# A change to a kernel

A Trainium2 kernel in raw Bass. Each change is traced through the code before it is run; then its result is given, and at the end why.

## The inputs

From the reference program:

~~~python
kernel_name = 'mk_vit_tower_cls_d1_tok_img256_r4_d1f86f'
~~~

The reference program's inputs, by name, type and shape:

~~~text
x: float32 [64, 64, 64, 1]
cls_tok: float32 [1, 1, 64]
L0_tok_p_w: float32 [3, 32]
L0_tok_p_b: float32 [32]
L0_tok_fw1: float32 [4, 32, 32, 12, 12, 2]
L0_tok_fw2: float32 [4, 32, 32, 12, 12, 2]
L0_tok_w_w: float32 [4, 32, 32]
L0_tok_w_b: float32 [4, 32]
L0_tok_bn_g: float32 [4, 32]
L0_tok_bn_b: float32 [4, 32]
L0_tok_q_w: float32 [32, 1]
L0_tok_q_b: float32 [1]
L0_attn_kln_weight: float32 [8, 1, 8]
L0_attn_kln_bias: float32 [8, 1, 8]
L0_attn_vln_weight: float32 [8, 1, 8]
L0_attn_vln_bias: float32 [8, 1, 8]
L0_ffn_router_w: float32 [8, 64]
L0_ffn_w1: float32 [8, 64, 64]
L0_ffn_b1: float32 [8, 64]
L0_ffn_w2: float32 [8, 64, 64]
L0_ffn_b2: float32 [8, 64]
~~~

## The kernel

This version passes the check below. Parts that the changes do not touch are left out, as marked.

~~~python
import numpy as np
import concourse.bass as bass
from concourse import mybir
from contextlib import ExitStack
BATCH, SIDE, CHANNELS, LAYERS = 64, 64, 32, 4
KX_HALF, KY = 12, 12
KX = 2 * KX_HALF
KYH = KY // 2
POSITIONS = SIDE * SIDE
SAMPLES = BATCH * POSITIONS
QUAD = 4
QUADS = BATCH // QUAD
FEATURE_ROWS = 3
PASSES = LAYERS - 1
# ... lines 15 to 19 left out
TOKENS = SIDE + 1
LN_EPS = 1e-5
SLOTS = BATCH // 2 + 1
GRID_LINE = np.linspace(0.0, 1.0, SIDE, dtype=np.float32)
GRID_SPREAD = float(np.mean((GRID_LINE.astype(np.float64) - 0.5) ** 2))
def transform_tables():
    kx = np.concatenate([np.arange(KX_HALF), [-KX_HALF], -np.arange(1, KX_HALF)]).astype(np.float64)
    ky = np.arange(KY, dtype=np.float64)
    pos = np.arange(SIDE, dtype=np.float64)
    ang = 2 * np.pi * np.outer(pos, ky) / SIDE
    fy = np.zeros((2, QUAD, 32, 2, KY, QUAD))
    for half in range(2):
        for j in range(QUAD):
            fy[half, j, :, 0, :, j] = np.cos(ang[half * 32:half * 32 + 32])
            fy[half, j, :, 1, :, j] = -np.sin(ang[half * 32:half * 32 + 32])
    fy = fy.reshape(2, 128, 96).transpose(1, 0, 2)
    fyt = np.zeros((QUAD, 32, 2, 32))
    for half in range(2):
        fyt[:, :, half, 0:KY] = np.cos(ang[half * 32:half * 32 + 32])
        fyt[:, :, half, KY:2 * KY] = -np.sin(ang[half * 32:half * 32 + 32])
    ang = 2 * np.pi * np.outer(pos, kx) / SIDE
    fx = np.zeros((2, SIDE, 2, KX))
    fx[0, :, 0], fx[1, :, 0] = np.cos(ang), np.sin(ang)
    fx[0, :, 1], fx[1, :, 1] = -np.sin(ang), np.cos(ang)
    fx2 = np.zeros((2, 4, 16, 2, 2, 2, 2, KX))
    for tile in range(4):
        for i in range(16):
            h, bb = tile // 2, tile % 2
            g, xx = i // 4, i % 4
            for layout, x in ((0, 16 * tile + i), (1, 16 * g + 8 * h + 4 * bb + xx)):
                for s in range(2):
                    fx2[layout, tile, i, s, :, s] = fx[:, x]
    fx2 = fx2.reshape(2, 128, 192).transpose(1, 0, 2)
    order = (np.arange(4)[:, None] + 4 * np.arange(16)[None, :]).reshape(-1)
    ang = 2 * np.pi * np.outer(kx, pos[order]) / SIDE
    ix = np.zeros((2, KX, 2, SIDE))
    ix[0, :, 0], ix[1, :, 0] = np.cos(ang), -np.sin(ang)
    ix[0, :, 1], ix[1, :, 1] = np.sin(ang), np.cos(ang)
    ix2 = np.zeros((128, 128))
# ... lines 59 to 69 stand in the diff
    grids[1] = GRID_LINE[None, :]
    p = np.arange(128)
    ident = np.eye(128, dtype=np.float32)
    average = (p[:, None] % 32 == p[None, :] % 32).astype(np.float32) / QUAD
    image_of = (p[:, None] // 32 == np.arange(32)[None, :]).astype(np.float32)
    split_rows = (p[:, None] % 64 == np.arange(32)[None, :]).astype(np.float32)
    head = np.arange(64) // HEAD_DIM
    heads = (head[:, None] == head[None, :]).astype(np.float32) / np.float32(TOKENS)
    heads = np.concatenate([heads, heads])
    sign = np.zeros((128, 1), np.float32)
    sign[0:32], sign[32:64] = 0.5, -0.5
    real = (p < 32).astype(np.float32)[:, None]
    ones = np.ones((128, 1), np.float32)
    line = np.tile(GRID_LINE - np.float32(0.5), (128, 1))
    picks = np.tile(np.repeat(np.eye(EXPERTS, dtype=np.float32), 64, axis=1), (3, 1))
    falling = np.tile(np.arange(EXPERTS, 0, -1, dtype=np.float32), (128, 1))
    return (grids.reshape(FEATURE_ROWS, POSITIONS),
            np.ascontiguousarray(np.concatenate([ident, average, image_of, heads, falling, split_rows, sign, real,
                                                 ones, line], axis=1)), picks)
def tower_kernel(nc, images, p_rows, p_cols, mode_w, conv_w, conv_t, layer_cols, q_cols, cls_tok, head_rows,
                 router_t, w1_t, b1_cols, w2_rows, b2_rows, fy_d, fx_d, fyt_d, fx2_d, ix_d, iy_d, grids_d, masks_d,
# ... lines 91 to 97 left out
    dram = lambda name, shape: nc.dram_tensor(name, shape, fp32, kind="Internal").ap()
    maps_d = dram("maps", [PASSES, QUADS, 128, POSITIONS])
    mixed_d = dram("mixed_modes", [2 * KX, KYH, CHANNELS, 2 * BATCH])
    half_d = dram("half_inverse", [KY * 2, 4, 16, BATCH * CHANNELS])
    proj_d = dram("projected_modes", [4, KY * KX_HALF * BATCH])
    line_d = dram("projected_half", [KY * 2, 4, 16, BATCH])
    tok_d = dram("token_maps", [BATCH, 8, 512])
    ctx = ExitStack()
    with ctx:
        def sem(name):
            return ctx.enter_context(nc.semaphore(name))
        def sems(name, n=2):
            return [sem(f"{name}{i}") for i in range(n)]
# ... lines 111 to 117 left out
        ps = ctx.enter_context(nc.psum_tensor("ps", [128, 8, 512], fp32))
        view = lambda at, n: arena[:, at:at + n]
        A_MODES = 0
        A_RING = A_MODES + BATCH * KY * KX_HALF
# ... lines 122 to 137 left out
        gtile = [t.rearrange("p (x n) -> p x n", x=16) for t in xhalf]
# ... lines 139 to 141 left out
        last_modes = view(A_G, KY * 768).rearrange("p (y n) -> p y n", y=KY)
# ... lines 143 to 145 left out
        spect = view(A_G, 576)
        expand = view(A_G + 576, BATCH * CHANNELS)
        expconv = view(A_G + 576 + BATCH * CHANNELS, BATCH // 2 * CHANNELS)
        first_stage = [view(at, 8 * 576).rearrange("p (q n) -> p q n", q=8) for at in (A_STAGE, A_OUT)]
        feats = [inputs_r[:, u * POSITIONS:(u + 1) * POSITIONS] for u in range(2)]
        exphigh, explow = small_r[:, 0:1024], small_r[:, 1024:2048]
        packed = view(A_RING, 2560)
        kx_last = view(A_RING + 2560, 768)
        x_last = view(A_RING, 768)
        g_last = view(A_RING + 3328, 1024).rearrange("p (x b) -> p x b", x=16)
        lines = view(A_RING, 2048)
        stream = [*h_out, *h_in, view(A_MODES, POSITIONS), view(A_MODES + POSITIONS, POSITIONS)]
        top = [A_SMALL]
        def take(n):
            top[0] += n
            return view(top[0] - n, n)
        fy = take(192).rearrange("p (h n) -> p h n", h=2)
        fx = take(48)
# ... lines 164 to 170 stand in the diff
        head_mask, falling, split_rows = masks[:, 288:352], masks[:, 352:360], masks[:, 360:392]
        sign, real, ones, line = masks[:, 392:393], masks[:, 393:394], masks[:, 394:395], masks[:, 395:459]
        conv_all = take(128 * (LAYERS + 1))
        wbd = [conv_all[:, 128 * l:128 * l + 128] for l in range(LAYERS)]
        wbd_t = conv_all[:, 128 * LAYERS:]
        lcols = [take(3) for _ in range(LAYERS)]
        qcols = take(2)
        p0, prow = take(32), take(32)
        pcol = take(4)
        prt = take(128)
        p0c, prc = take(32), take(32)
        sums_x2 = take(64)
        sums_oo, sums_ox = take(KY), take(KY)
        weighed = take(KY)
        gam = take(3)
        gam_all = take(6)
        by_x, by_y, junk_x, junk_y = (take(64) for _ in range(4))
        first_row, junk_row = take(64), take(64)
        cols2 = take(2)
        (x2_sum, m_sum, pair_sum, zero_sum, r1, r2, r3, mean, var, root, inv, t2, t4, qp, q4, qbias, eps_col,
         skip_sum, square_sum, unused, f1, f2, f3, f4) = (take(1) for _ in range(24))
        scale = [take(1) for _ in range(LAYERS)]
        shift = [take(1) for _ in range(LAYERS)]
        placed = take(124)
        mode_q = take(32)
        hrows = take(256)
# ... lines 197 to 199 left out
        layer_in = sem("layer_in")
        tables_in, late_in, zeroed, grids_in = sem("tables_in"), sem("late_in"), sem("zeroed"), sem("grids_in")
        img_turned, part_full, spect_full = sem("img_turned"), sem("part_full"), sem("spect_full")
        part_a, part_v, spect_a, spect_v = sem("part_a"), sem("part_v"), sem("spect_a"), sem("spect_v")
        exp_ready, prt_ready, prod_full, conv_exp = sem("exp_ready"), sem("prt_ready"), sem("prod_full"), sem("conv_exp")
        exp_high, exp_low = sem("exp_high"), sem("exp_low")
        squared, gam_ready, gam_full, gam_read = sem("squared"), sem("gam_ready"), sem("gam_full"), sem("gam_read")
        spread_full_0, spread_ev_0 = sem("first_full"), sems("first_ev")
        first_st = sem("first_st")
        f_in, f_high, f_low = sems("f_in"), sem("f_high"), sem("f_low")
        modes_st = sems("modes_st")
        w_in, signed = sems("w_in", RING), sem("signed")
        mix_full, mix_ev, mix_sq = sem("mix_full"), sem("mix_ev"), sem("mix_sq")
        x2_full, x2_ev = sem("x2_full"), sem("x2_ev")
        mix_st, kx_in = sems("mix_st"), sems("kx_in")
        ix_full, ix_ev, ix_st, ix_head = sem("ix_full"), sems("ix_ev"), sems("ix_st"), sem("ix_head")
        cols_ready, cols_full, var_ready, root_ready = (sem("cols_ready"), sem("cols_full"), sem("var_ready"),
                                                        sem("root_ready"))
        norm_ready = sem("norm_ready")
        ld = [sems("ld_a"), sems("ld_b")]
        g_in = sems("g_in")
        map_st = sems("map_st")
        a_full, a_free = sems("a_full"), sems("a_free")
        h_turned, y_full, y_turned = sem("h_turned"), sem("y_full"), sem("y_turned")
        xs_full, xs_ev = sem("xs_full"), sem("xs_ev")
        q_ready, q_full, q_read = sem("q_ready"), sem("q_full"), sem("q_read")
        z_ready = sem("z_ready")
        pm_full, pm_ev, pm_st = sem("pm_full"), sem("pm_ev"), sem("pm_st")
        kl_in, xl_full, xl_ev, xl_st, gl_in = sem("kl_in"), sem("xl_full"), sem("xl_ev"), sem("xl_st"), sem("gl_in")
        stream_in, fin_full = sems("stream_in", 6), sem("fin_full")
        bank_full, bank_ev, line_st = sem("bank_full"), sem("bank_ev"), sem("line_st")
        vchain = sem("vchain")
        COLS = SLOTS * DIM
        MAPS = (BATCH // 2) * DIM
        TCOLS = SLOTS * 128
        as_slots = lambda t: t.rearrange("p (s d) -> p s d", d=DIM)
        as_heads = lambda t: t.rearrange("p (g d) -> p g d", d=HEAD_DIM)
        top[0] = A_P
        h0, n1, dev, sq, kk, vk, hsum = (take(COLS) for _ in range(7))
        pick = take(256).bitcast(bf16)
        b2p = [take(DIM // 2).bitcast(bf16) for _ in range(3)]
        assert top[0] <= A_SMALL
        top[0] = 0
        n1t = take(TCOLS)
        hid = [n1t] + [take(TCOLS) for _ in range(EXPERTS // 2 - 1)]
        combt = take(TCOLS // 2).bitcast(bf16)
# ... lines 246 to 266 left out
        tok_in, cls_in = sem("tok_in"), sem("cls_in")
        ln_sum, ln_root = sem("ln_sum"), sem("ln_root")
        n1_ready, kv_ready = sem("n1_ready"), sem("kv_ready")
        n2_ready = sem("n2_ready")
        job_full = sems("job_full")
        job_ev = sems("job_ev")
        n2_high = sem("n2_high")
        parted = sem("parted")
        exp_out = sem("exp_out")
        spread_full, spread_ev = sem("spread_full"), sem("spread_ev")
        split_ready = sem("split_ready")
        out_ready = sem("out_ready")
        stored = sem("stored")
# ... lines 280 to 299 left out
        def sync_late_constants(sp):
            for i in range(2):
                rows = slice(64 * i, 64 * i + 64)
                sp.dma_start(router[rows], router_t).then_inc(tok_in, 16)
                sp.dma_start(w1[rows].rearrange("p (e f) -> p e f", e=EXPERTS), w1_t).then_inc(tok_in, 16)
# ... lines 305 to 324 left out
        def spans(a, n):
            return slice(a, a + n), slice(HEADS * a, HEADS * (a + n))
# ... lines 327 to 336 left out
        def scalar_tokens(act):
            def evac(k, dst, rows, width):
                wait_full(act, k)
                src = ps[0:rows, bank(k):bank(k) + 4, :].rearrange("p b n -> p (b n)")[:, 0:width]
# ... lines 341 to 355 left out
            def gelu(p):
                for i, (at, n) in enumerate(PARTS):
# ... lines 358 to 368 left out
        def tensor_tokens(pe):
            def begin(k):
                pe.wait_ge(job_ev[k % 2], k // 2)
            def cols(k, rows, width):
                return ps[rows, bank(k):bank(k) + 4, :].rearrange("p b n -> p (b n)")[:, 0:width]
            def turn(k, tiles, source, rows):
                begin(k)
                for i, t in enumerate(tiles):
                    last = nc.tensor.transpose(cols(k, rows, 2048)[:, 128 * i:128 * i + 128], source[:, t, :],
# ... lines 378 to 380 left out
            low, high = slice(0, 64), slice(64, 128)
# ... lines 382 to 384 left out
            for k, tiles in zip((J_N1T, J_N1T2, J_N1C), groups):
                turn(k, tiles, as_slots(n1), low)
# ... lines 387 to 391 left out
            for e, k in ((0, J_KV), (1, J_KV2)):
                begin(k)
                rows = slice(64 * e, 64 * e + 64)
                for t in range(BATCH // 2):
                    last = nc.tensor.matmul(cols(k, low, 2048)[:, 64 * t:64 * t + 64], k3[rows, t, :],
                                            v3[rows, t, :], start=True, stop=True)
                last.then_inc(job_full[k % 2], 1)
            for k, tiles in ((J_ATT, groups[0]), (J_ATT2, groups[1])):
                for e in range(2):
# ... lines 401 to 403 left out
                    for i, t in enumerate(tiles):
                        last = nc.tensor.matmul(cols(k, slice(64 * e, 64 * e + 64), 2048)[:, 64 * i:64 * i + 64],
# ... lines 406 to 419 left out
            for i, (k, tiles) in enumerate(zip((J_N2T, J_N2T2, J_N2C), groups)):
                pe.wait_ge(n2_ready, i + 1)
                begin(k)
                for j, t in enumerate(tiles):
                    for rows in (low, high):
                        last = nc.tensor.matmul(cols(k, rows, 2048)[:, 128 * j:128 * j + 128], as_slots(n2)[:, t, :],
# ... lines 426 to 431 left out
            for t in range(SLOTS):
                for i, part in enumerate((rth, rtl)):
                    last = nc.tensor.matmul(cols(J_LOG, slice(0, 128), 264)[:, 8 * t:8 * t + 8],
                                            n2r[:, 128 * t:128 * t + 128], part, start=(i == 0), stop=(i == 1))
            last.then_inc(job_full[J_LOG % 2], 1)
            def up(p):
                for i, (at, n) in enumerate(PARTS):
                    k = J_UP + 3 * p + i
                    begin(k)
                    for j, part in enumerate((w1h, w1l)):
# ... lines 442 to 449 left out
            for i, tiles in enumerate(groups):
                turn(J_CT + i, tiles, comb3, slice(0, 24))
            for i in range(3):
                wait_evacuated(pe, J_CT + i)
            def second_layer(k, step, c, width, parts, first, last_one):
                weights, tokens = step
                for i, (at, n) in enumerate(parts):
# ... lines 457 to 464 left out
            for p in range(EXPERTS // 2):
                for j, (at, n) in enumerate(SPREAD):
# ... lines 467 to 475 left out
                    if j < 4:
                        if p == 0:
                            for i, bias in enumerate(biases):
# ... lines 479 to 486 left out
            for i, step in enumerate(biases + experts):
# ... lines 488 to 490 left out
            for c in range(16):
                last = nc.tensor.transpose(cols(J_OUT + 2, slice(0, 128), 2048)[:, 128 * c:128 * c + 128],
# ... lines 493 to 495 left out
            nc.tensor.transpose(cols(J_OUT + 3, slice(0, 128), 64), outt[0:64, 2048:2176], ident[0:64, 0:64])\
                .then_inc(job_full[(J_OUT + 3) % 2], 1)
        def vector_first_norms(dve, link, a, n, k):
            sl, hd = spans(a, n)
            at = slice(DIM * a, DIM * (a + n))
# ... lines 501 to 532 left out
        def vector_chain(dve, links):
# ... lines 534 to 537 left out
            for i, (a, n) in enumerate(NORMED):
# ... lines 539 to 544 left out
            dve.wait_ge(fin_full, QUADS)
# ... lines 546 to 561 left out
            def last_norm(i, a, n):
                x3, d3, q3 = (as_slots(t)[:, a:a + n, :] for t in (h1, dev, sq))
                at = slice(DIM * a, DIM * (a + n))
# ... lines 565 to 589 left out
            for i, (k, (at, n)) in enumerate(zip((J_N2T, J_N2T2, J_N2C), PARTS)):
# ... lines 591 to 643 left out
            for p in range(EXPERTS // 2):
                for j, (at, n) in enumerate(SPREAD):
# ... lines 646 to 654 left out
            for i in range(2):
                here = slice(1024 * i, 1024 * i + 1024)
# ... lines 657 to 661 left out
        def layout(l):
            return l % 2
        SETS = {}
        order = []
        for q in range(QUADS + 1):
            for h in range(2):
                if q < QUADS:
# ... lines 669 to 671 left out
        for i, key in enumerate(order):
# ... lines 673 to 676 left out
        def quad_of(l, q):
            return QUADS * l + q
        def slot_use(l, q):
            return QUADS // 2 * l + q // 2
        def mode_of(l, ky):
            return KY * l + ky
        def stores_before(l):
            return 16 * QUADS * l
        def mix_order(l):
            steps = []
            for p in range(KYH):
                steps += [("mix", 2 * p), ("mix", 2 * p + 1)]
                if p and l < PASSES and p < KYH - 1:
                    steps.append(("inverse", p - 1))
            if l < PASSES:
                steps += [("sums", 0), ("inverse", KYH - 2), ("norm", 0), ("inverse", KYH - 1)]
            else:
                steps += [("sums", 0), ("norm", 0)]
# ... lines 695 to 700 stand in the diff
        block = ctx.enter_context(nc.Block())
        @block.sync
        def _(sp):
            for dst, src in ((img[0:BATCH, :], images), (fy.rearrange("p h n -> p (h n)"), fy_d), (fx, fx_d),
                             (masks, masks_d), (p0, p_rows[0:1, :].broadcast_to([128, 32]))):
                sp.dma_start(dst, src).then_inc(tables_in, 16)
            for j in range(QUAD):
                sp.dma_start(pcol[32 * j:32 * j + 32, :], p_cols).then_inc(tables_in, 16)
            sp.wait_ge(zeroed, 4)
            for row in (BATCH, 96):
                sp.dma_start(img[row:row + FEATURE_ROWS, :], grids_d).then_inc(grids_in, 16)
            sp.dma_start(prow[BATCH:BATCH + FEATURE_ROWS, :], p_rows[1:4, :]).then_inc(grids_in, 16)
            def features(u):
                for row in (0, 64):
                    sp.dma_start(img[row:row + 32, :], images[32 * u:32 * u + 32, :]).then_inc(f_in[u], 16)
            sp.wait_ge(img_turned, 1)
            sp.wait_ge(gam_ready, 1)
            sp.wait_ge(squared, 1)
# ... lines 719 to 732 left out
            def store_columns(ky, a, b, done):
                sp.dma_start(half_d[2 * ky:2 * ky + 2].rearrange("r x g n -> (r x g) n")[:, a:b],
# ... lines 735 to 742 left out
                                     .rearrange("o (k n) -> o k n", n=2 * BATCH)).then_inc(mix_st[p % 2], 16)
            def bring_back(l, p):
                sp.wait_ge(mix_st[p % 2], 64 * (KYH // 2 * l + p // 2 + 1))
                if p >= 2:
                    sp.wait_ge(ix_full, 2 * mode_of(l, 2 * (p - 2) + 1) + 2)
                for h in range(2):
                    sp.dma_start(kxin[p % 2][64 * h:64 * h + 48].rearrange("k (o n) -> k o n", o=16),
                                 mixed_d[:, p, 16 * h:16 * h + 16, :]).then_inc(kx_in[p % 2], 16)
            def store_inverse(l, ky):
                for g in range(2):
                    sp.wait_ge(ix_ev[g], mode_of(l, ky) + 1)
                if ky < KY - 1:
                    store_columns(ky, 0, 2048, ix_st[ky % 2])
                else:
                    store_columns(ky, 0, HEAD, ix_head)
            def input_load(l, q, h):
                sp.dma_start(half(h_in[q % 2], h), maps_d[l - 1, q, :, 2048 * h:2048 * h + 2048])\
# ... lines 760 to 766 stand in the diff
                    store_modes(l, p)
                    if p == 0 and l:
                        for q in range(2):
                            sp.wait_ge(map_st[q], stores_before(l))
                            for h in range(2):
                                input_load(l, q, h)
                    bring_back(l, p)
                    if p:
                        for ky in (2 * p - 2, 2 * p - 1):
                            store_inverse(l, ky)
                for ky in (KY - 2, KY - 1):
                    store_inverse(l, ky)
                sp.wait_ge(ix_st[0], 16 * KYH * (l + 1))
                sp.wait_ge(ix_st[1], 16 * (KYH * (l + 1) - 1))
                sp.wait_ge(ix_head, 16 * (l + 1))
                g_load(0)
                store_columns(KY - 1, HEAD, 2048, ix_st[1])
                sp.wait_ge(ix_st[1], 16 * KYH * (l + 1))
                g_load(1)
            def layer_pass(l):
                for q in range(QUADS):
                    for h in range(2):
                        for pair in range(2):
                            sp.wait_ge(a_free[pair], set_of(l, "out", q, h) + 1)
                        if l < PASSES - 1 or q < QUADS - 2:
                            sp.dma_start(maps_d[l, q, :, 2048 * h:2048 * h + 2048], half(h_out[q % 2], h))\
                              .then_inc(map_st[q % 2], 16)
                        if l and q + 2 < QUADS:
                            input_load(l, q + 2, h)
                    if q + 2 < QUADS:
                        g_load(q + 2)
            for l in range(PASSES):
                mix(l)
                layer_pass(l)
            FIRST = (QUADS - 2, QUADS - 1)
            CONSUMED = [*FIRST, *range(QUADS - 2)]
            def stream_load(k):
                sp.dma_start(stream[k % 6], maps_d[PASSES - 1, CONSUMED[k]]).then_inc(stream_in[k % 6], 16)
            for s in range(2):
                sp.wait_ge(map_st[s], stores_before(PASSES) - 32)
            for pair in range(2):
                sp.wait_ge(a_full[pair], PER_PASS * PASSES)
            stream_load(2)
            stream_load(3)
            sp.wait_ge(x2_full, mode_of(LAYERS - 1, KY - 1) + 1)
# ... lines 812 to 815 left out
            for k in range(6, QUADS):
                sp.wait_ge(fin_full, k - 5)
                stream_load(k)
            sp.wait_ge(fin_full, QUADS)
# ... lines 820 to 824 left out
                      .then_inc(line_st, 16)
            sp.wait_ge(line_st, 16 * 8)
            for c in range(len(GROUPS)):
                group_load(sp, c)
            sync_tokens(sp)
        @block.gpsimd
        def _(pool):
            def weights(l, ky):
                pool.dma_start(ring[ky % RING].rearrange("p k n -> p (k n)"), mode_w[l, ky])\
                    .then_inc(w_in[ky % RING], 16)
            def negate(l, ky):
                pool.wait_ge(w_in[ky % RING], 16 * (KY // RING * l + ky // RING + 1))
                for m in range(2):
                    w = ring[ky % RING][64 * m + 32:64 * m + 64, :, 0:32]
                    nc.gpsimd.tensor_scalar(w, w, -1.0, None, ALU.mult).then_inc(signed, 1)
            pool.wait_ge(zeroed, 3)
            for l in range(LAYERS):
                for j in range(QUAD):
# ... lines 843 to 849 stand in the diff
            for j in range(QUAD):
                pool.dma_start(wbd_t[32 * j:32 * j + 32, 32 * j:32 * j + 32], conv_t).then_inc(layer_in, 16)
            pool.dma_start(hrows.rearrange("p (a d) -> p a d", a=4),
                           head_rows.unsqueeze(0).broadcast_to([128, 4, DIM])).then_inc(late_in, 16)
            for ky in range(RING):
                weights(0, ky)
            for s in range(2):
                pool.wait_ge(spread_ev_0[s], 4)
            for j in range(QUAD):
                for r in range(2):
                    for m in range(2):
                        at = 144 * (2 * r + m)
                        dst = modes_run[64 * m + 32 * r:64 * m + 32 * r + 32, 0:32]\
                            .rearrange("p (q j) t n -> p j q (t n)", j=QUAD)[:, j]
                        pool.dma_start(dst, first_stage[0][32 * j:32 * j + 32, :, at:at + 144])\
                            .then_inc(modes_st[0], 16)
            for ky in range(RING):
                negate(0, ky)
            def place(l, batch):
                pool.wait_ge(xs_ev, 2 * quad_of(l, 4 * batch + 3) + 2)
                if batch == 0:
                    pool.wait_ge(x2_full, mode_of(l, KY - 1) + 1)
# ... lines 872 to 880 left out
            for l in range(LAYERS):
                for ky in range(KY):
                    pool.wait_ge(mix_full, mode_of(l, ky) + 1)
                    if ky + RING < KY:
# ... lines 885 to 887 left out
                    else:
                        if ky + RING == KY:
                            negate(l, KY - 1)
                        if l + 1 < LAYERS:
                            weights(l + 1, ky + RING - KY)
                if l + 1 < LAYERS:
                    for ky in range(RING):
                        negate(l + 1, ky)
                    for batch in range(QUADS // 4):
                        place(l, batch)
            pool.wait_ge(pm_ev, 1)
            for k in range(4):
                pool.dma_start(proj_d[:, 0:8192].rearrange("i (b k n) -> k i b n", k=4, n=512)[k],
                               packed[32 * k:32 * k + 4, 0:2048].rearrange("i (b n) -> i b n", n=512))\
                    .then_inc(pm_st, 16)
            pool.wait_ge(pm_ev, 2)
            for k in range(2):
                pool.dma_start(proj_d[:, 8192 + 512 * k:8704 + 512 * k], packed[32 * k:32 * k + 4, 2048:2560])\
                    .then_inc(pm_st, 16)
            pool.wait_ge(pm_st, 16 * 6)
            for i in range(4):
                m, ri = i // 2, i % 2
                row = 24 * ri + 12 * m
                pool.dma_start(kx_last[row:row + 12].rearrange("k (y b) -> k y b", b=BATCH),
                               proj_d[i].rearrange("(y k b) -> k y b", y=KY, k=KX_HALF)).then_inc(kl_in, 16)
            pool.wait_ge(xl_ev, 1)
            pool.dma_start(line_d.rearrange("(y r) x g b -> (r x g) y b", r=2),
# ... lines 915 to 921 stand in the diff
            act.wait_ge(zeroed, 5)
            nc.scalar.activation(inputs[0:BATCH, 0:POSITIONS], img[0:BATCH], ACT.Square, accum_out=square_sum[0:BATCH])\
                .then_inc(squared, 1)
            for h in range(2):
                act.wait_ge(part_full, h + 1)
                for ri in range(2):
                    src = ps[0:64, 2 * h:2 * h + 2, 0:384].rearrange("p b (c n) -> p n b c", c=4)
                    last = nc.scalar.copy(part[64 * ri:64 * ri + 64, :, 16 * h:16 * h + 16:2]
                                          .rearrange("p k (b c) -> p k b c", c=4), src[:, 48 * ri:48 * ri + 48])
                last.then_inc(part_a, 1)
            by_run = spect.rearrange("p (a t y k) -> p t y a k", a=4, t=2, y=KYH)
            def spect_part(copy, h):
                src = ps[:, 4 + h, 0:288].rearrange("p (y t a k) -> p t y a k", t=2, a=4, k=KX_HALF)
                for t in range(2):
                    last = copy(by_run[:, t, 3 * h:3 * h + 3], src[:, t])
                return last
            act.wait_ge(spect_full, 1)
            spect_part(nc.scalar.copy, 0).then_inc(spect_a, 1)
# ... lines 940 to 942 left out
            for q in range(0, QUADS, 2):
# ... lines 944 to 952 left out
            def mixed_target(l, ky):
                if l < PASSES:
                    return mixed[ky // 2 % 2].rearrange("p (h k e b) -> p e h k b", h=2, e=2, b=BATCH)[:, ky % 2]
                return last_modes[:, ky].rearrange("p (h k b) -> p h k b", h=2, b=BATCH)
            def mix(l):
                for what, n in mix_order(l):
                    if what == "mix":
                        i = mode_of(l, n)
                        act.wait_ge(mix_full, i + 1)
                        if n >= 4 and l < PASSES:
# ... lines 963 to 965 left out
                        if n == 0 and 0 < l < PASSES:
                            for s in range(2):
                                act.wait_ge(map_st[s], stores_before(l))
                            act.wait_ge(h_turned, 2 * QUADS * l)
# ... lines 970 to 987 left out
            def relu(l, q, h):
                if q >= 2:
                    act.wait_ge(map_st[q % 2], 32 * slot_use(l, q))
                    act.wait_ge(h_turned, 2 * quad_of(l, q - 2) + 2)
                for pair in range(2):
                    act.wait_ge(a_full[pair], set_of(l, "out", q, h) + 1)
# ... lines 994 to 996 left out
            def square(l, q, h):
                for pair in range(2):
                    act.wait_ge(a_full[pair], set_of(l, "next", q, h) + 1)
# ... lines 1000 to 1003 left out
            def modes_evac(l, q, b):
# ... lines 1005 to 1007 left out
                act.wait_ge(xs_full, 2 * quad_of(l, q) + b + 1)
# ... lines 1009 to 1011 left out
            for l in range(PASSES):
                mix(l)
                act.wait_ge(norm_ready, l + 1)
                for q in range(QUADS + 1):
                    if q < QUADS:
# ... lines 1017 to 1019 left out
                    if q < QUADS:
# ... lines 1021 to 1033 left out
            for g in range(4):
                act.wait_ge(bank_full, g + 1)
# ... lines 1036 to 1043 left out
        def _(pe):
# ... lines 1045 to 1047 left out
            for h in range(2):
                for d in range(8 * h, 8 * h + 8):
                    for yh in range(2):
                        last = nc.tensor.matmul(ps[:, d // 4, 96 * (d % 4):96 * (d % 4) + 96],
                                                blocks[:, yh, d], fy[:, yh, :], start=(yh == 0), stop=(yh == 1))
# ... lines 1053 to 1055 left out
            for ky in range(KY):
                last = nc.tensor.matmul(ps[:, 4 + ky // 6, 48 * (ky % 6):48 * (ky % 6) + 48],
                                        part[:, 4 * ky:4 * ky + 4, :].rearrange("p j c -> p (j c)"), fx,
# ... lines 1059 to 1074 left out
            for q in range(QUADS):
# ... lines 1076 to 1082 left out
            def mode_products(l, ky):
# ... lines 1084 to 1088 left out
                for turn in range(2):
                    for k in range(6):
                        for m in range(2):
                            bank_k = (turn + m) % 2
                            kk_ = 6 * bank_k + k
                            rows = slice(64 * m, 64 * m + 64)
                            last = nc.tensor.matmul(ps[rows, 2 * s + bank_k, 64 * k:64 * k + 64], w[rows, kk_, :],
                                                    modes[rows, :, t, y, kk_], start=True, stop=True)
                    if turn:
# ... lines 1098 to 1100 left out
                    for m in range(2):
                        b = (turn + m) % 2
                        rows = slice(64 * m, 64 * m + 64)
                        last = nc.tensor.matmul(ps[rows, 4 + b, 0:384], wbd[l][rows, 64 * m:64 * m + 64],
                                                modes[rows, :, t, y, 6 * b:6 * b + 6].rearrange("p b k -> p k b"),
                                                start=True, stop=True)
                last.then_inc(x2_full, 1)
            def inverse(l, p):
                pe.wait_ge(kx_in[p % 2], 32 * (KYH // 2 * l + p // 2 + 1))
                rows = kxin[p % 2].rearrange("k (o e b) -> k e o b", e=2, b=BATCH)
                for e in range(2):
                    i = mode_of(l, 2 * p + e)
                    for g in range(2):
                        pe.wait_ge(ix_ev[1 - g], i + g)
                        for h in range(2):
                            last = nc.tensor.matmul(ps[:, 6 + h, :], ix[64 * h:64 * h + 48, :],
                                                    rows[64 * h:64 * h + 48, e, :, 32 * g:32 * g + 32], start=True,
# ... lines 1118 to 1122 left out
            def mix(l):
# ... lines 1124 to 1127 left out
                else:
# ... lines 1129 to 1131 left out
                    pe.wait_ge(xs_ev, 2 * QUADS * l)
# ... lines 1133 to 1139 left out
            def free_pair(l, kind, q, h, pair):
                if SETS[kind, q, h]:
                    pe.wait_ge(a_free[pair], set_of(l, kind, q, h))
                else:
                    pe.wait_ge(mix_sq, mode_of(l, KY - 1) + 1)
            def blocks32(w, source, h, pair, last_one):
                for x in range(4):
                    for r in (2 * pair, 2 * pair + 1):
                        rows = slice(32 * r, 32 * r + 32)
                        at = 2048 * h + 512 * x
                        last = nc.tensor.matmul(ps[32 * x:32 * x + 32, r, :], w[rows, 32 * r:32 * r + 32],
                                                source[rows, at:at + 512], start=True, stop=last_one)
                return last
            def out_set(l, q, h):
                s = q % 2
                if l:
                    pe.wait_ge(ld[s][h], 16 * (slot_use(l - 1, q) + 1))
                if l:
                    for pair in range(2):
                        free_pair(l, "out", q, h, pair)
                        blocks32(wbd[l], h_in[s], h, pair, False)
                else:
                    for pair in range(2):
                        free_pair(l, "out", q, h, pair)
                    if q in (0, 8) and h == 0:
                        pe.wait_ge(exp_low, 1)
                        pe.wait_ge(f_low, q // 8 + 1)
                    for i, w in enumerate((exphigh, explow)):
                        for g in range(4):
                            at = 1024 * g + 512 * h
                            nc.tensor.matmul(ps[:, g, :], w[:, 128 * (q % 8):128 * (q % 8) + 128],
# ... lines 1171 to 1189 stand in the diff
                    blocks32(wbd[l + 1], h_out[q % 2], h, pair, True).then_inc(a_full[pair], 1)
            def y_transform(l, q, yh):
                n = quad_of(l, q)
                pe.wait_ge(h_turned, 2 * n + 2)
                if n:
                    pe.wait_ge(xs_ev, 2 * n)
                    pe.wait_ge(y_turned, 2 * n)
                for x in range(4):
                    for r in range(4):
                        rows = slice(32 * r, 32 * r + 32)
                        here = turned[rows, 2048 * yh:2048 * yh + 2048]
                        if layout(l):
                            src = here.rearrange("p (h j e x c) -> p h e x j c", h=2, j=4, e=2, c=32)[:, x // 2, x % 2]
                        else:
                            src = here.rearrange("p (h g n) -> p g h n", h=2, g=4)[:, x]
                        last = nc.tensor.matmul(ps[32 * x:32 * x + 32, 4 + r, :], fyt[rows, yh, :], src,
                                                start=(yh == 0), stop=(yh == 1))
                if yh:
                    last.then_inc(y_full, 1)
            def x_transform(l, q, b):
                pe.wait_ge(y_turned, 2 * quad_of(l, q) + 2)
                for y in range(3 * b, 3 * b + 3):
                    for r in range(2):
                        for t in range(2):
                            ky = 2 * y + t
                            at = 64 * (KY * r + ky)
                            last = nc.tensor.matmul(ps[64 * t:64 * t + 64, 4 + b, 96 * (y - 3 * b):96 * (y - 3 * b) + 96],
                                                    spectra[:, at:at + 64], fx2[:, layout(l), r, :], start=(r == 0),
                                                    stop=(r == 1))
                last.then_inc(xs_full, 1)
            for l in range(PASSES):
                mix(l)
                for q in range(QUADS + 1):
                    if q < QUADS:
# ... lines 1224 to 1228 left out
                    if q < QUADS:
# ... lines 1230 to 1249 left out
            last.then_inc(pm_full, 1)
            pe.wait_ge(z_ready, 1)
            CONSUMED = [QUADS - 2, QUADS - 1, *range(QUADS - 2)]
            for k, q in enumerate(CONSUMED):
                if k >= 2:
                    pe.wait_ge(stream_in[k % 6], 16 * ((k - 2) // 6 + 1 if k % 6 >= 2 else k // 6))
                for g in range(4):
                    for h in range(2):
                        at = 2048 * h + 512 * g
                        last = nc.tensor.matmul(ps[64 * h:64 * h + 64, g, :], placed[:, 60 - 4 * q:124 - 4 * q],
                                                stream[k % 6][:, at:at + 512], start=(k == 0), stop=False)
                last.then_inc(fin_full, 1)
                if k == 5:
                    pe.wait_ge(kl_in, 64)
                    pe.wait_ge(pm_ev, 2)
                    for b in range(2):
                        last = nc.tensor.matmul(ps[:, 5 + b, 0:384], ix[0:48, :], kx_last[0:48, 384 * b:384 * b + 384],
# ... lines 1267 to 1279 stand in the diff
            links = [0]
            def link(ins):
                links[0] += 1
                ins.then_inc(vchain, 1)
                dve.wait_ge(vchain, links[0])
            tt, ts, stt = nc.vector.tensor_tensor, nc.vector.tensor_scalar, nc.vector.scalar_tensor_tensor
            ttr = nc.vector.tensor_tensor_reduce
            nc.vector.memset(img[64:128, :], 0.0).then_inc(zeroed, 1)
            nc.vector.memset(prow, 0.0).then_inc(zeroed, 1)
            nc.vector.memset(conv_all, 0.0).then_inc(zeroed, 1)
            nc.vector.memset(prt, 0.0).then_inc(zeroed, 1)
            nc.vector.memset(eps_col, BN_EPS).then_inc(zeroed, 1)
            link(nc.vector.memset(placed, 0.0))
            link(nc.vector.memset(pair_sum, 0.0))
            dve.wait_ge(tables_in, 16 * 9)
            dve.wait_ge(grids_in, 48)
            dve.wait_ge(zeroed, 5)
            nc.vector.transpose(first_map.rearrange("p (h c x) -> p x h c", h=2, x=SIDE),
                                img.rearrange("p (x h y) -> p x h y", h=2, x=SIDE)).then_inc(img_turned, 1)
# ... lines 1299 to 1312 left out
            x3 = img[0:BATCH].rearrange("p (x y) -> p x y", y=SIDE)
# ... lines 1314 to 1339 left out
            for q in range(1, QUADS, 2):
# ... lines 1341 to 1363 left out
            def of_mode(l, ky):
                if l < PASSES:
                    return mixed[ky // 2 % 2].rearrange("p (h k e b) -> p e h k b", h=2, e=2, b=BATCH)[:, ky % 2]
                return last_modes[:, ky].rearrange("p (h k b) -> p h k b", h=2, b=BATCH)
            def mode_sums(l, ky):
# ... lines 1369 to 1372 left out
                if ky == 0:
                    buf = spectra if l < PASSES else turned
# ... lines 1375 to 1398 left out
            def norm_sums(l):
                dve.wait_ge(mix_sq, mode_of(l, KY - 1) + 1)
                dve.wait_ge(x2_ev, mode_of(l, KY - 1) + 1)
# ... lines 1402 to 1404 left out
                link(nc.vector.reduce_sum(r1, weighed[:, 1:KY], AX.X))
# ... lines 1406 to 1441 left out
            def turn_map(l, q, h):
                n = quad_of(l, q)
# ... lines 1444 to 1450 left out
            def turn_spectra(l, q):
                n = quad_of(l, q)
# ... lines 1453 to 1455 left out
                for e in range(2):
                    if layout(l):
# ... lines 1458 to 1463 left out
            for l in range(PASSES):
                mix(l)
                for q in range(QUADS + 1):
                    if q:
                        turn_spectra(l, q - 1)
                    if q < QUADS:
# ... lines 1470 to 1483 left out
INPUTS = ["images", "p_rows", "p_cols", "mode_w", "conv_w", "conv_t", "layer_cols", "q_cols", "cls_tok", "head_rows",
          "router_t", "w1_t", "b1_cols", "w2_rows", "b2_rows", "fy", "fx", "fyt", "fx2", "ix", "iy", "grids", "masks",
          "picks"]
def laid_out(x, cls_tok, L0_tok_p_w, L0_tok_p_b, L0_tok_fw1, L0_tok_fw2, L0_tok_w_w, L0_tok_w_b, L0_tok_bn_g,
# ... lines 1488 to 1490 left out
    p_rows = np.concatenate([a(L0_tok_p_w), a(L0_tok_p_b).reshape(1, -1)])
    falling = [0, *range(KX_HALF - 1, 0, -1)]
    f = np.stack([a(L0_tok_fw1), a(L0_tok_fw2)[:, :, :, falling]])
    f = f.transpose(1, 5, 0, 2, 4, 6, 3)
    mode_w = np.stack([f, f[:, :, :, :, :, ::-1]], axis=3).reshape(LAYERS, KY, 128, KX_HALF * 64)
    cols = np.stack([a(L0_tok_w_b), a(L0_tok_bn_g), a(L0_tok_bn_b)], axis=2)
    layer_cols = np.tile(cols, (1, QUAD, 1))
    q_cols = np.stack([np.tile(a(L0_tok_q_w)[:, 0], QUAD), np.tile(a(L0_tok_q_b), 128)], axis=1)
    head_rows = np.stack([a(v).reshape(-1) for v in
                          (L0_attn_kln_weight, L0_attn_kln_bias, L0_attn_vln_weight, L0_attn_vln_bias)])
    fy, fx, fyt, fx2, ix, iy = transform_tables()
    grids, masks, picks = shape_tables()
    return {
        "images": a(x).reshape(BATCH, POSITIONS), "p_rows": p_rows, "p_cols": p_rows.T, "mode_w": mode_w,
        "conv_w": a(L0_tok_w_w), "conv_t": a(L0_tok_w_w)[LAYERS - 1].T, "layer_cols": layer_cols, "q_cols": q_cols,
        "cls_tok": a(cls_tok).reshape(1, DIM),
        "head_rows": head_rows, "router_t": a(L0_ffn_router_w).T, "w1_t": a(L0_ffn_w1).transpose(1, 0, 2),
        "b1_cols": a(L0_ffn_b1).reshape(EXPERTS // 2, 128).T, "w2_rows": a(L0_ffn_w2).reshape(EXPERTS // 2, 128, DIM)
        .transpose(1, 0, 2), "b2_rows": a(L0_ffn_b2), "fy": fy, "fx": fx, "fyt": fyt, "fx2": fx2, "ix": ix, "iy": iy,
# ... lines 1510 to 1517 left out
        array = np.ascontiguousarray(laid[name])
# ... lines 1519 to 1524 left out
~~~

## The check

Each version is built for the chip and then run in the instruction-level simulator with its race detector on. The run must end, and the outputs must be finite and agree with the reference within bounds. A version can fail by a data race, a semaphore race, a deadlock, NaN or inf, wrong values, a read of memory that it has not written, or a refusal by the build. The simulator fills memory that was never written with NaN and refuses most reads of bytes that still belong to an earlier tile.

## Change 1, to the kernel above

~~~diff
--- before.py
+++ after.py
@@ -59,11 +59,12 @@
     ix2[0:48] = ix2[64:112] = (ix / SIDE).reshape(48, 128)
     ang = 2 * np.pi * np.outer(ky, pos) / SIDE
     weight = np.where(ky == 0, 1.0, 2.0)[:, None] / SIDE
-    iy = np.zeros((4, KY, 2, 4, SIDE))
-    for x in range(4):
-        iy[x, :, 0, x], iy[x, :, 1, x] = weight * np.cos(ang), -weight * np.sin(ang)
+    iy = np.zeros((2, 64, 2, SIDE))
+    for x in range(2):
+        rows = np.stack([weight * np.cos(ang), -weight * np.sin(ang)], axis=1).reshape(2 * KY, SIDE)
+        iy[:, 2 * KY * x:2 * KY * x + 2 * KY, x] = rows
     table = lambda a, rows: np.ascontiguousarray(a.reshape(rows, -1), dtype=np.float32)
-    return (table(fy, 128), table(fx, 128), table(fyt, 128), table(fx2, 128), table(ix2, 128), table(iy, 96))
+    return (table(fy, 128), table(fx, 128), table(fyt, 128), table(fx2, 128), table(ix2, 128), table(iy, 128))
 def shape_tables():
     grids = np.ones((FEATURE_ROWS, SIDE, SIDE), np.float32)
     grids[0] = GRID_LINE[:, None]
@@ -164,7 +165,7 @@
         fyt = take(64).rearrange("p (h n) -> p h n", h=2)
         fx2 = take(384).rearrange("p (l r n) -> p l r n", l=2, r=2)
         ix = take(128)
-        iy = take(256)
+        iy = take(128)
         MASKS = 128 + 128 + 32 + 64 + 8 + 32 + 3 + 64
         masks = take(MASKS)
         ident, average, image_of = masks[:, 0:128], masks[:, 128:256], masks[:, 256:288]
@@ -695,6 +696,10 @@
             return steps
         def staged(l, batch):
             return (1 if batch % 2 == 0 else 0) + 2 * l + batch // 2
+        def tile_rows(x):
+            at = 64 * (x // 2) + 24 * (x % 2)
+            return slice(at, at + 24)
+        TURNS = (((0, 0), (1, 1)), ((0, 2), (1, 3)), ((0, 1), (1, 0)), ((0, 3), (1, 2)))
         def inverse_evac(copy, ky, g):
             return copy(xhalf[ky % 2].rearrange("p (g b h o) -> p g h b o", g=2, h=2, o=16)[:, g],
                         ps[:, 6:8, :].rearrange("p h (o b) -> p h b o", o=16))
@@ -760,7 +765,7 @@
                   .then_inc(ld[q % 2][h], 16)
             def g_load(q):
                 for x in range(4):
-                    sp.dma_start(gtile[q % 2][24 * x:24 * x + 24], half_d[:, x, :, 128 * q:128 * q + 128])\
+                    sp.dma_start(gtile[q % 2][tile_rows(x)], half_d[:, x, :, 128 * q:128 * q + 128])\
                       .then_inc(g_in[q % 2], 16)
             def mix(l):
                 for p in range(KYH):
@@ -843,7 +848,7 @@
                     pool.dma_start(wbd[l][32 * j:32 * j + 32, 32 * j:32 * j + 32], conv_w[l]).then_inc(layer_in, 16)
                 if l == 0:
                     for dst, src in ((fyt.rearrange("p h n -> p (h n)"), fyt_d),
-                                     (fx2.rearrange("p l r n -> p (l r n)"), fx2_d), (ix, ix_d), (iy[0:96, :], iy_d),
+                                     (fx2.rearrange("p l r n -> p (l r n)"), fx2_d), (ix, ix_d), (iy, iy_d),
                                      (qcols, q_cols)):
                         pool.dma_start(dst, src).then_inc(layer_in, 16)
                 pool.dma_start(lcols[l], layer_cols[l]).then_inc(layer_in, 16)
@@ -915,7 +920,7 @@
                            x_last.rearrange("p (y b) -> p y b", b=BATCH)).then_inc(xl_st, 16)
             pool.wait_ge(xl_st, 16)
             for x in range(4):
-                pool.dma_start(g_last[24 * x:24 * x + 24], line_d[:, x]).then_inc(gl_in, 16)
+                pool.dma_start(g_last[tile_rows(x)], line_d[:, x]).then_inc(gl_in, 16)
         @block.scalar
         def _(act):
             act.wait_ge(tables_in, 16 * 9)
@@ -1171,19 +1176,21 @@
                                              feats[q // 8][:, at:at + 512], start=(i == 0), stop=False)
                 if h == 0:
                     pe.wait_ge(g_in[s], 64 * (slot_use(l, q) + 1))
-                for b in range(4):
+                for i, turn in enumerate(TURNS):
                     for n in range(2):
-                        if layout(l):
-                            for x in range(4):
-                                last = nc.tensor.matmul(ps[32 * x:32 * x + 32, b, 256 * n:256 * n + 256],
-                                                        gtile[s][0:96, 4 * x + 2 * h + n, 32 * b:32 * b + 32],
-                                                        iy[0:96, :], start=False, stop=(n == 1))
-                        else:
-                            last = nc.tensor.matmul(ps[:, b, 256 * n:256 * n + 256],
-                                                    gtile[s][0:96, 4 * b + 2 * h + n, :], iy[0:96, :], start=False,
-                                                    stop=(n == 1))
-                    if b % 2:
-                        last.then_inc(a_full[b // 2], 1)
+                        for half_x, b in turn:
+                            rows = slice(64 * half_x, 64 * half_x + 48)
+                            at = 256 * n + 128 * half_x
+                            if layout(l):
+                                for x in range(4):
+                                    last = nc.tensor.matmul(ps[32 * x:32 * x + 32, b, at:at + 128],
+                                                            gtile[s][rows, 4 * x + 2 * h + n, 32 * b:32 * b + 32],
+                                                            iy[rows, :], start=False, stop=(i >= 2))
+                            else:
+                                last = nc.tensor.matmul(ps[:, b, at:at + 128], gtile[s][rows, 4 * b + 2 * h + n, :],
+                                                        iy[rows, :], start=False, stop=(i >= 2))
+                    if i >= 2:
+                        last.then_inc(a_full[i - 2], 1)
             def next_set(l, q, h):
                 for pair in range(2):
                     free_pair(l, "next", q, h, pair)
@@ -1267,13 +1274,17 @@
                                                 start=True, stop=True)
                     last.then_inc(xl_full, 1)
             pe.wait_ge(gl_in, 64)
-            for g in range(4):
-                for h in range(2):
-                    for n in range(2):
-                        last = nc.tensor.matmul(ps[64 * h:64 * h + 64, g, 256 * n:256 * n + 256],
-                                                g_last[0:96, 4 * g + 2 * h + n, :], iy[0:96, :], start=False,
-                                                stop=(n == 1))
-                last.then_inc(bank_full, 1)
+            for i, turn in enumerate(TURNS):
+                for n in range(2):
+                    for half_x, g in turn:
+                        rows = slice(64 * half_x, 64 * half_x + 48)
+                        at = 256 * n + 128 * half_x
+                        for h in range(2):
+                            last = nc.tensor.matmul(ps[64 * h:64 * h + 64, g, at:at + 128],
+                                                    g_last[rows, 4 * g + 2 * h + n, :], iy[rows, :], start=False,
+                                                    stop=(i >= 2))
+                if i >= 2:
+                    last.then_inc(bank_full, 2)
             tensor_tokens(pe)
         @block.vector
         def _(dve):
~~~

### Trace

1. The hunks, in order.
 - Table: `iy` goes from (4, KY, 2, 4, SIDE), 96x256, to (2, 64, 2, SIDE), 128x128.
 - `iy = take(128)` replaces 256 columns.
 - `tile_rows` and `TURNS` are new names.
 - `g_load` writes `gtile` at `tile_rows(x)`, with semaphore `g_in`.
 - The `iy` load covers all 128 rows, with semaphore `layer_in`.
 - The `g_last` load uses `tile_rows(x)`, with semaphore `gl_in`.
 - `out_set` splits K=96 into two 48-row products on PSUM banks 0-3, with `a_full`.
 - The final loop does the same on banks 0-3, with `bank_full` raised by 2.

2. Table values. `np.stack([...], axis=1)` is (12, 2, 64), reshaped to (24, 64), so row 2*ky+r holds cos for r=0 and -sin for r=1. For x=0 it fills rows 0:24 of both halves with column group 0. For x=1 it fills rows 24:48 with column group 1. Flattened, half 1 starts at row 64, and x=1 occupies columns 64:128. Rows 48:64 and 112:128 are zero. The old row was 24x+2ky+r, so the order within a tile is unchanged. The broadcast of (24, 64) into (2, 24, 64) is legal, and `table(iy, 128)` gives 128x128.

3. Space and the load. `take(128)` holds one partition's 128 floats; later small buffers move down by 128 columns, so the region shrinks. `(iy, iy_d)` is [128,128] on both sides, and the number of DMAs on `layer_in` is unchanged, so its wait totals still hold.

4. `tile_rows`: x=0 gives 0:24, x=1 gives 24:48, x=2 gives 64:88, x=3 gives 88:112. The source `half_d[:, x, :, 128*q:...]` has 24 rows, so shapes match. Does `gtile` have partition 111? It is a rearrangement of `xhalf`, and `inverse_evac` fills it from `ps[:, 6:8, :]` on 128 partitions. It does.

5. Are the newly overwritten rows 96:112 of `xhalf` still being stored? `g_load(0)` follows `sp.wait_ge(ix_st[0], 16 * KYH * (l + 1))`, for l=0 96, which is six even-ky stores of the whole buffer. `g_load(1)` follows the same full count on `ix_st[1]`. The stores cover (r x g), all 128 rows, so the waits cover the new rows too. The Trainium skill states that the full completion increment means the data has landed.

6. Reuse in the pass. `g_load(q + 2)` comes after `a_free[pair]` reached the h=1 "out" set for both pairs. That evacuation waits on `a_full`. If `a_full[1]` rose before the last read of `gtile`, the load would race. It rises after turn 3, which is the last turn. The Trainium skill's TensorE page says matmuls complete in program order, so the final matmul's increment covers both row halves.

7. Column coverage. Half 0 writes columns 256n to 256n+127 (x=0,1), half 1 writes 256n+128 to 256n+255 (x=2,3). The old layout was 256n+64x. With x=3, n=1: 256+128+64=448, the same. Stationary slices `4*b+2*h+n` and, for odd l, `4*x+2*h+n` with `32*b` match the removed lines.

8. Turn order against banks. Turn 0: half 0 to bank 0, half 1 to bank 1. Turn 1: half 0 to bank 2, half 1 to bank 3. Turn 2: half 0 to bank 1, half 1 to bank 0. Turn 3: half 0 to bank 3, half 1 to bank 2. Every bank gets both halves once. Banks 0 and 1 finish in turn 2, which raises `a_full[0]`; banks 2 and 3 finish in turn 3, which raises `a_full[1]`. One increment per pair per set, as before. Turn 3 does not touch banks 0 or 1, so their evacuation may overlap it.

9. Can two row tiles meet in one bank? Inside a turn the halves use different banks. Bank 1 passes from half 1 (turn 0) to half 0 (turn 2) with all of turn 1, four matmuls or sixteen in the odd layout, between. Bank 3 passes from turn 1 to turn 3 in the same way. At entry with l>0, `blocks32` ends on banks 2 and 3 from row tiles 2 and 3, while turn 0 uses banks 0 and 1; bank 2 is touched next only in turn 1. At entry with l=0 the preceding matmuls use full rows and end on bank 3. Afterwards `next_set` waits in `free_pair` for each pair's evacuation, and `y_transform` writes banks 4-7.

10. Operand legality. K=48 at partitions 0 and 64, with both operands starting alike, is the form `ix[64 * h:64 * h + 48, :]` uses. Outputs start at 0/32/64/96 or 0/64, matching the column-tile starts the Trainium skill lists. Each writes 128 fp32 columns, inside one bank.

11. Accumulation. Every new matmul has `start=False`; in `out_set` the base was opened by `blocks32` or the `exphigh` product over the entire bank, so the written bits are set on every column. `stop=(i >= 2)` leaves half 0 of bank 0 without its own stop. Does that break the sum? The Trainium skill's PSUM page says `last_mm` acts like flag 0, and the removed code left columns 0:256 without a stop too. Turn 2 puts stop on n=0 and then writes n=1 in the same bank; these are disjoint columns, with no `start` between, so the data stands.

12. The tail. `g_last` is 1024 columns on 128 partitions inside the old ring. Its DMA follows `xl_st`, after the last layer's products, so new rows 96:112 hold no live weights. `gl_in` still reaches 64. `lines` ends at A_RING+2048, below A_RING+3328.

13. `bank_full`. The old values were 1 to 4; now they are 2 after turn 2 and 4 after turn 3. The scalar loop waits `g + 1`. For g=0 and 1 the value 2 means banks 0 and 1 are done; for g=2 and 3 the value 4 means banks 2 and 3 are done. A wait for 1 or 3 is met by exactly one increment. Is an increment of 2 legal on a matmul? The Trainium skill's overview lists compute semaphores as incremented by 1, which leaves a doubt. Nothing printed shows the builder refusing a larger amount, so this remains a risk without a shown failure.

14. Names. `turn` in the tail is a local of the tensor block; `mode_products` and `tensor_tokens` bind their own. `half_x` does not shadow `half`.

15. Weighing. The table, row placement, bank rotation and counts agree. The riskiest new access is the pair of row tiles sharing banks across turns, closed by the order in `TURNS` together with `a_full[i - 2]` after turns 2 and 3. The remaining doubt is `then_inc(bank_full, 2)`. The forecast is a pass.

Verdict before the run: it passes the check (chance of passing: 82 in 100).

### Result

The version failed with a data race.

~~~text
PsumBankConflict: PSUM bank conflict (core 0): PE WRITE(ps) and the earlier PE WRITE(ps) both use PSUM bank 1, partitions 0-31, and nothing orders them: the earlier instruction is PE instruction #477 and engine PE is only synchronized with PE instructions through #465. PSUM collision: two Tensor Engine matmuls from different row tiles (stationary operands at SBUF partitions 64 and 0, tiling mode 64x128) write the same PSUM bank quadrant (partitions 0-127 and 0-127) without ordering. The PE array runs different row tiles of one tiling mode concurrently; on trn2 this is NRT error 1004 (PSUM_COLLISION) at 4 or more fp32 columns per matmul and silently wrong sums at 1-2 columns.
Prior Instruction I-3687 :  PE Matmult out=[dt.float32@ps_set+896:[[4096, 128], [1, 128]]] in=[dt.float32@arena_set+2743936:[[42280, 48], [1, 128]], dt.float32@arena_set+2732672:[[42280, 48], [1, 128]]] start_tensor_calc=False stop_tensor_calc=False tile_size=(64, 128) tile_position=(64, 0) 
Current Instruction I-3692 :  PE Matmult out=[dt.float32@ps_set+512:[[4096, 128], [1, 128]]] in=[dt.float32@arena_set+38016:[[42280, 48], [1, 128]], dt.float32@arena_set+26624:[[42280, 48], [1, 128]]] start_tensor_calc=False stop_tensor_calc=True tile_size=(64, 128) tile_position=(0, 0) 
~~~

## Trying a fix

The message names two TensorE writes to PSUM bank 1: I-3687 at `ps` offset 896, from the row tile at partition 64, and I-3692 at offset 512, from the row tile at partition 0. In `TURNS` these are turn 0's last product (`half_x` 1, n=1, column 384) and turn 2's first (`half_x` 0, n=0). Turn 1's four products, I-3688 to I-3691, lie between, but they supply no wait: PE is synchronized only through #465, and the earlier write is #477. Splitting K=96 into two row tiles that share each bank set this off. Queue order does not separate row tiles, so PE must wait for turn 0 before turn 2 and for turn 1 before turn 3. The tail loop repeats the slip on banks 0-3 and needs the same waits.

~~~diff
--- before.py
+++ after.py
@@ -701,4 +701,6 @@
             return slice(at, at + 24)
         TURNS = (((0, 0), (1, 1)), ((0, 2), (1, 3)), ((0, 1), (1, 0)), ((0, 3), (1, 2)))
+        row_turn = sem("row_turn")
+        row_turns = [0]
         def inverse_evac(copy, ky, g):
             return copy(xhalf[ky % 2].rearrange("p (g b h o) -> p g h b o", g=2, h=2, o=16)[:, g],
@@ -1178,4 +1180,6 @@
                     pe.wait_ge(g_in[s], 64 * (slot_use(l, q) + 1))
                 for i, turn in enumerate(TURNS):
+                    if i >= 2:
+                        pe.wait_ge(row_turn, row_turns[0] + i - 3)
                     for n in range(2):
                         for half_x, b in turn:
@@ -1192,4 +1196,7 @@
                     if i >= 2:
                         last.then_inc(a_full[i - 2], 1)
+                    else:
+                        last.then_inc(row_turn, 1)
+                        row_turns[0] += 1
             def next_set(l, q, h):
                 for pair in range(2):
@@ -1276,4 +1283,6 @@
             pe.wait_ge(gl_in, 64)
             for i, turn in enumerate(TURNS):
+                if i >= 2:
+                    pe.wait_ge(row_turn, row_turns[0] + i - 3)
                 for n in range(2):
                     for half_x, g in turn:
@@ -1286,4 +1295,7 @@
                 if i >= 2:
                     last.then_inc(bank_full, 2)
+                else:
+                    last.then_inc(row_turn, 1)
+                    row_turns[0] += 1
             tensor_tokens(pe)
         @block.vector
~~~

Turns 0 and 1 each raise `row_turn` once. Turn 2 waits for the count less one, turn 3 for the whole count, so every second visit to a bank follows its first. Both increments precede the waits in PE's own stream, so no deadlock arises, and turn 1's uncounted increment follows turn 0's in matmul order. One semaphore is added. A fault hidden so far, such as the `bank_full` step of 2, is the main remaining risk. Chance of passing: 85 in 100.

The patched version stopped with an error in the simulator.

~~~text
RuntimeError: I-3695: start=False matmul into ps outside an open accumulation group in that PSUM bank (none started, already stopped, or the data belongs to another group): missing start=True?
~~~

### A second try, on top of the first

The first fault is gone: the run passes the turn 2 write it stopped at and now shows an accumulation fault that it hid. The message refuses I-3695, a `start=False` product into `ps` outside an open group. With one number likely taken by the new wait, turn 2 is 3693 (`half_x` 0, bank 1, n=0), 3694 (bank 0), then 3695 (bank 1, n=1). `stop=(i >= 2)` already gave I-3693 a stop, closing bank 1's group before its n=1 columns were added. The removed code stopped only at n=1. A repair must put the stop on each bank's last product: turn 2 or 3 with n=1. Both layouts of `out_set` and the tail carry the slip. Adding a start instead would clear the bank's written bits while sums are still owed.

~~~diff
--- before.py
+++ after.py
@@ -1190,8 +1190,8 @@
                                     last = nc.tensor.matmul(ps[32 * x:32 * x + 32, b, at:at + 128],
                                                             gtile[s][rows, 4 * x + 2 * h + n, 32 * b:32 * b + 32],
-                                                            iy[rows, :], start=False, stop=(i >= 2))
+                                                            iy[rows, :], start=False, stop=(i >= 2 and n == 1))
                             else:
                                 last = nc.tensor.matmul(ps[:, b, at:at + 128], gtile[s][rows, 4 * b + 2 * h + n, :],
-                                                        iy[rows, :], start=False, stop=(i >= 2))
+                                                        iy[rows, :], start=False, stop=(i >= 2 and n == 1))
                     if i >= 2:
                         last.then_inc(a_full[i - 2], 1)
@@ -1292,5 +1292,5 @@
                             last = nc.tensor.matmul(ps[64 * h:64 * h + 64, g, at:at + 128],
                                                     g_last[rows, 4 * g + 2 * h + n, :], iy[rows, :], start=False,
-                                                    stop=(i >= 2))
+                                                    stop=(i >= 2 and n == 1))
                 if i >= 2:
                     last.then_inc(bank_full, 2)
~~~

Each bank now gets its stop in its second turn at n=1, after every other product into the same partitions. In the odd layout the four `x` products, and in the tail the two `h` products, stop once on their own partitions, as the removed code did. No count or wait moves. Parts not yet reached, the odd layout and the tail with `bank_full` raised by 2, could still hide a fault, but they follow the same order. Chance of passing: 86 in 100.

The patched version passed the check.

The run confirms that no row-tile conflict or closed group remains under the check, the odd layout and the tail included; the patched version was not run on a chip. The waits on `row_turn` cure the ordering fault. The moved stop only meets the simulator's rule on groups; by the PSUM page a chip would form the same sums with or without it. What the waits give up is overlap: turn 2 cannot start before turn 0 completes, nor turn 3 before turn 1 completes. The two-tile split stays, and `bank_full` still rises by 2.

## Why change 1 failed

The deciding rule is in the first message and in the Trainium skill's PSUM page: two TensorE writes from different row tiles of one tiling mode may not use one PSUM bank quadrant at once, and software must order them. Before the change each product into banks 0-3 in these loops took `gtile[s][0:96, ...]` or `g_last[0:96, ...]`, so no bank received two row tiles of one mode.

The second fault has its own rule: the simulator refuses a `start=False` matmul issued as these are, after a stop has closed the group in the bank and partitions that it writes and while none is open there. The stop belongs on the last product into a bank's partitions; the removed `stop=(n == 1)` kept to that. By the PSUM page `last_mm` acts like flag 0, so this stop would not change the sums on a chip.

A collision on a chip at 4 or more fp32 columns per matmul, as here, gives error 1004, by the message. Whether four intervening matmuls already keep these two writes apart is not run, so harm is unclear.

The trace in hindsight. Step 9 found the right place and closed it wrongly: "Bank 1 passes from half 1 (turn 0) to half 0 (turn 2) with all of turn 1 ... between." It took distance in issue order as an ordering. In-order completion says nothing of when the later write begins.

Step 15 repeated the error by naming "the order in `TURNS`" and `a_full[i - 2]` as the closing lines; the latter tells the evacuation that a pair of banks is done, and orders no two turns of one set.

Step 11 saw the stop on n=0 followed by n=1 in the same bank and let it pass, because the columns are disjoint and the flag does nothing to the data. That holds for the values but not for the check, which closes the group for every column of the bank on those partitions. The removed code left columns 0:256 without a stop of their own, yet it put no product after the stop into the same bank and partitions.

Step 13's doubt about `then_inc(bank_full, 2)` was no fault in this check: the patched version keeps that increment of 2.

To carry over. When a contraction is split into row tiles of one tiling mode that write the same 32-partition quadrants of one PSUM bank, look for a completion wait or an explicit drain between the last write from one row tile and the first from the other; intervening matmuls do not count as either. Then check that the stop sits on the last product into the bank's partitions.
